# Attention stage: reordering the tensor engine's work in a block's diagonal unit, with the shift wait, the row-sum accumulation and the max transpose moved

A Trainium2 kernel in raw Bass, reviewed for correctness before it was run.

## The reference

~~~python
import numpy as np
import jax
import jax.numpy as jnp
def _softmax(x, axis=-1):
    return jax.nn.softmax(x, axis=axis)
def _gelu(x):
    return jax.nn.gelu(x, approximate=True)
def _silu(x):
    return jax.nn.silu(x)
def _sigmoid(x):
    return jax.nn.sigmoid(x)
def _layernorm(x, axis=-1, eps=1e-05):
    m = jnp.mean(x, axis=axis, keepdims=True)
    v = jnp.var(x, axis=axis, keepdims=True)
    return (x - m) / jnp.sqrt(v + eps)
def _scatter_add(tgt, idx, src, axis=0):
    return tgt.at[idx].add(src)
def _segment_sum(src, seg, n):
    return jax.ops.segment_sum(src, seg, n)
kernel_name = 'mk_adj_ffn_d1_adj_r2_994187'
def setup_inputs(seed: int=0):
    np.random.seed(seed)
    _w = jnp.asarray
    def _rec_inputs():
        import jax
        import jax.numpy as jnp
        _gk = jax.random.key(seed)
        x = -0.0005207 + 1.001 * jax.random.normal(jax.random.fold_in(_gk, 1), (8192, 128), jnp.float32)
        _w = (1.0 + jnp.arange(8192, dtype=jnp.float32)) ** (-0.5)
        _w = _w / _w.mean()
        _pij = jnp.clip(0.00195312 * _w[:, None] * _w[None, :], 0.0, 1.0)
        _a = jax.random.uniform(jax.random.fold_in(_gk, 2), (8192, 8192)) < _pij
        _a = jnp.logical_or(_a, jnp.eye(8192, dtype=bool))
        _af = _a.astype(jnp.float32)
        _af = _af * jax.random.uniform(jax.random.fold_in(_gk, 3), (8192, 8192), jnp.float32, 0.05, 1)
        adj = _af
        return (x, adj)
    x, adj = _rec_inputs()
    def _L0_gnn_setup():
        import jax, jax.numpy as jnp
        import numpy as np
        N = 4096
        D_IN = 128
        D_OUT = 128
        key = jax.random.key(seed)
        k1, k2, k3 = jax.random.split(key, 3)
        x = jax.random.normal(k1, (N, D_IN), dtype=jnp.float32)
        adj = jax.random.uniform(k2, (N, N), dtype=jnp.float32)
        W = jax.random.normal(k3, (D_OUT, D_IN), dtype=jnp.float32) * (1.0 / np.sqrt(D_IN))
        return {'x': x, 'adj': adj, 'W': W}
    _L0_gnn_all = _L0_gnn_setup()
    _L0_gnn_in = {k: v for k, v in _L0_gnn_all.items() if k in ('W',)}
    del _L0_gnn_all
    def _L0_ffn_setup():
        import jax, jax.numpy as jnp
        import numpy as np
        B, T, C = (64, 192, 128)
        NH, NKV = (4, 2)
        HD = C // NH
        NREP = NH // NKV
        NE, TOPK = (8, 2)
        HID = int(8 / 3 * C)
        EPS_RMS = 1e-06
        def _rope_tables(t_len):
            inv_freq = 1.0 / 10000.0 ** (np.arange(0, HD, 2, dtype=np.float32) / HD)
            t = np.arange(t_len, dtype=np.float32)
            freqs = np.outer(t, inv_freq)
            emb = np.concatenate([freqs, freqs], axis=-1)
            return (jnp.asarray(np.cos(emb)), jnp.asarray(np.sin(emb)))
        def _rotate_half(x):
            h = x.shape[-1] // 2
            return jnp.concatenate([-x[..., h:], x[..., :h]], axis=-1)
        def _rmsnorm(v, w):
            return v * jax.lax.rsqrt(jnp.mean(v * v, axis=-1, keepdims=True) + EPS_RMS) * w
        key = jax.random.key(seed)
        ks = jax.random.split(key, 10)
        s = lambda k, shape: jax.random.normal(k, shape, jnp.float32) * 0.02
        return {'x': jax.random.normal(ks[0], (B, T, C), jnp.float32), 'ln1_w': jnp.ones((C,), jnp.float32), 'ln2_w': jnp.ones((C,), jnp.float32), 'wq': s(ks[1], (NH * HD, C)), 'wk': s(ks[2], (NKV * HD, C)), 'wv': s(ks[3], (NKV * HD, C)), 'wo': s(ks[4], (C, C)), 'router_w': s(ks[5], (NE, C)), 'w1': s(ks[6], (NE, HID, C)), 'w2': s(ks[7], (NE, C, HID)), 'w3': s(ks[8], (NE, HID, C))}
    _L0_ffn_all = _L0_ffn_setup()
    _L0_ffn_in = {k: v for k, v in _L0_ffn_all.items() if k in ('ln1_w', 'ln2_w', 'wq', 'wk', 'wv', 'wo', 'router_w', 'w1', 'w2', 'w3')}
    del _L0_ffn_all
    return {'x': x, 'adj': adj, 'L0_gnn_W': _L0_gnn_in['W'], 'L0_ffn_ln1_w': _L0_ffn_in['ln1_w'], 'L0_ffn_ln2_w': _L0_ffn_in['ln2_w'], 'L0_ffn_wq': _L0_ffn_in['wq'], 'L0_ffn_wk': _L0_ffn_in['wk'], 'L0_ffn_wv': _L0_ffn_in['wv'], 'L0_ffn_wo': _L0_ffn_in['wo'], 'L0_ffn_router_w': _L0_ffn_in['router_w'], 'L0_ffn_w1': _L0_ffn_in['w1'], 'L0_ffn_w2': _L0_ffn_in['w2'], 'L0_ffn_w3': _L0_ffn_in['w3']}
def reference(x, adj, L0_gnn_W, L0_ffn_ln1_w, L0_ffn_ln2_w, L0_ffn_wq, L0_ffn_wk, L0_ffn_wv, L0_ffn_wo, L0_ffn_router_w, L0_ffn_w1, L0_ffn_w2, L0_ffn_w3):
    import jax
    import jax.numpy as jnp
    def _L0_gnn_ref(x, adj, W):
        import jax, jax.numpy as jnp
        import numpy as np
        N = 4096
        D_IN = 128
        D_OUT = 128
        A_hat = adj + jnp.eye(adj.shape[0], dtype=adj.dtype)
        d_inv_sqrt = jnp.sum(A_hat, axis=1) ** (-0.5)
        A_norm = d_inv_sqrt[:, None] * A_hat * d_inv_sqrt[None, :]
        support = x @ W.T
        out = A_norm @ support
        return jax.nn.relu(out)
    def _L0_ffn_ref(x, ln1_w, ln2_w, wq, wk, wv, wo, router_w, w1, w2, w3):
        import jax, jax.numpy as jnp
        import numpy as np
        B, T, C = (64, 192, 128)
        NH, NKV = (4, 2)
        HD = C // NH
        NREP = NH // NKV
        NE, TOPK = (8, 2)
        HID = int(8 / 3 * C)
        EPS_RMS = 1e-06
        def _rope_tables(t_len):
            inv_freq = 1.0 / 10000.0 ** (np.arange(0, HD, 2, dtype=np.float32) / HD)
            t = np.arange(t_len, dtype=np.float32)
            freqs = np.outer(t, inv_freq)
            emb = np.concatenate([freqs, freqs], axis=-1)
            return (jnp.asarray(np.cos(emb)), jnp.asarray(np.sin(emb)))
        def _rotate_half(x):
            h = x.shape[-1] // 2
            return jnp.concatenate([-x[..., h:], x[..., :h]], axis=-1)
        def _rmsnorm(v, w):
            return v * jax.lax.rsqrt(jnp.mean(v * v, axis=-1, keepdims=True) + EPS_RMS) * w
        Bx, Tx, Cx = x.shape
        h = _rmsnorm(x, ln1_w)
        q = (h @ wq.T).reshape(Bx, Tx, NH, HD).transpose(0, 2, 1, 3)
        k = (h @ wk.T).reshape(Bx, Tx, NKV, HD).transpose(0, 2, 1, 3)
        v = (h @ wv.T).reshape(Bx, Tx, NKV, HD).transpose(0, 2, 1, 3)
        cos, sin = _rope_tables(Tx)
        cos, sin = (cos[None, None], sin[None, None])
        q = q * cos + _rotate_half(q) * sin
        k = k * cos + _rotate_half(k) * sin
        k = jnp.repeat(k, NREP, axis=1)
        v = jnp.repeat(v, NREP, axis=1)
        scores = jnp.einsum('bhtd,bhsd->bhts', q, k) / jnp.sqrt(jnp.float32(HD))
        causal = jnp.tril(jnp.ones((Tx, Tx), dtype=bool))
        scores = jnp.where(causal[None, None], scores, jnp.float32(-1e+30))
        att = jax.nn.softmax(scores, axis=-1)
        y = jnp.einsum('bhts,bhsd->bhtd', att, v).transpose(0, 2, 1, 3).reshape(Bx, Tx, Cx)
        x = x + y @ wo.T
        flat = _rmsnorm(x, ln2_w).reshape(-1, Cx)
        probs = jax.nn.softmax(flat @ router_w.T, axis=-1)
        tp, ti = jax.lax.top_k(probs, TOPK)
        tp = tp / (jnp.sum(tp, axis=-1, keepdims=True) + 1e-09)
        weights = jnp.sum(tp[..., None] * jax.nn.one_hot(ti, NE, dtype=flat.dtype), axis=1)
        out = jnp.zeros_like(flat)
        for e in range(NE):
            hh = jax.nn.silu(flat @ w1[e].T) * (flat @ w3[e].T)
            out = out + weights[:, e:e + 1] * (hh @ w2[e].T)
        return x + out.reshape(Bx, Tx, Cx)
    x = x + _L0_gnn_ref(_layernorm(x, axis=-1), adj, L0_gnn_W)
    x = x + _L0_ffn_ref(_layernorm(x, axis=-1)[None], L0_ffn_ln1_w, L0_ffn_ln2_w, L0_ffn_wq, L0_ffn_wk, L0_ffn_wv, L0_ffn_wo, L0_ffn_router_w, L0_ffn_w1, L0_ffn_w2, L0_ffn_w3)[0]
    return x
_drawn_inputs = setup_inputs
def setup_inputs(seed=0):
    import zlib
    import numpy as np
    out = dict(_drawn_inputs(seed))
    spreads = {'L0_ffn_ln1_w': (1.0, 0.6), 'L0_ffn_ln2_w': (1.0, 0.6)}
    factors = {'L0_ffn_wq': 8.0,
     'L0_ffn_wk': 8.0,
     'L0_ffn_wv': 8.0,
     'L0_ffn_wo': 8.0,
     'L0_ffn_router_w': 8.0,
     'L0_ffn_w1': 8.0,
     'L0_ffn_w2': 8.0,
     'L0_ffn_w3': 8.0}
    for name, (base, spread) in spreads.items():
        noise = np.random.default_rng([zlib.crc32(name.encode()), seed]).standard_normal(out[name].shape)
        drawn = base * np.exp(spread * noise) if base else spread * noise
        out[name] = jnp.asarray(drawn.astype(out[name].dtype))
    for name, factor in factors.items():
        out[name] = (out[name] * factor).astype(out[name].dtype)
    return out
~~~

## The kernel before

This version passed the check below.

Parts that the change does not touch are left out, as marked.

~~~python
from contextlib import ExitStack
import concourse.bass as bass
from concourse import mybir
from concourse.alu_op_type import AluOpType as ALU
F32 = mybir.dt.float32
F16 = mybir.dt.float16
BF16 = mybir.dt.bfloat16
ACT = mybir.ActivationFunctionType
AX_X = mybir.AxisListType.X
ds = bass.ds
P = 128
C = 128
SUB = 4
BT = SUB * P
NH, NKV, HD = 4, 2, 32
NREP = NH // NKV
NE = 8
HID = int(8 / 3 * C)
FT = 3
FW = -(-HID // FT)
FWS = [min(FW, HID - f * FW) for f in range(FT)]
LN_EPS = 1e-5
RMS_EPS = 1e-6
MASKED = -1e30
SHIFT_ROW = 3 * HD
STACK = 3 * HD + 1
# ... lines 27 to 35 left out
CENTER_STEPS, SQUARE_STEPS = 3, 2
# ... lines 37 to 44 left out
def graph_stage(nc, NB, dram, keep):
    R = min(8, NB)
    PER_SLOT = NB // R
    HALF = NB // 2
    assert NB % R == 0 and NB >= 4 and HALF % 2 == 0
    at_turn = max(1, NB // 2)
    with ExitStack() as ctx:
        sb = lambda name, shape, dt=F32: ctx.enter_context(nc.sbuf_tensor(name, shape, dt))
        ps = lambda name, shape: ctx.enter_context(nc.psum_tensor(name, shape, F32))
        sem = lambda name: ctx.enter_context(nc.semaphore(name))
# ... lines 55 to 139 left out
        def _(sp):
# ... lines 141 to 161 left out
            for g in range(NB):
                if g < R:
                    sp.wait_ge(group_summed, NB * NB + g - R + 1)
                    sp.wait_ge(group_gathered, NB * NB + g - R + 1)
                else:
                    sp.wait_ge(group_multiplied, g - R + 1)
                load_group(0, g)
# ... lines 169 to 216 left out
        PASS_ONE = CENTER_STEPS + SQUARE_STEPS + 2
        PASS_TWO = 2 + CENTER_STEPS + SQUARE_STEPS + 2 + SQUARE_STEPS + 1 + 8
        @block.vector
        def _(dve):
            with dve.Fori(0, NB) as strip:
                steps = Steps(dve, dve_step, strip * PASS_ONE)
                here = ds(strip * SUB, SUB)
                def add_group(g):
                    dve.wait_ge(slot_loaded[g % R], (strip * PER_SLOT + (g // R + 1)) * 16)
                    if g == 0:
                        add = nc.vector.tensor_copy(partial_degree[:], ring[:, 0, :])
                    else:
                        add = nc.vector.tensor_tensor(partial_degree[:], partial_degree[:], ring[:, g % R, :],
                                                      ALU.add)
# ... lines 231 to 295 left out
        def _(act):
# ... lines 297 to 314 left out
            def finish_strip(strip, n, bank, products):
# ... lines 316 to 336 left out
                act.dma_start(dram["q_lo"][:, cols], q_lo[:]).then_inc(split_stored, 16)
                for kv in range(NKV):
                    row = kv * NREP * HD
                    for part, src in ((0, k_hi), (1, k_lo), (2, k_hi)):
                        act.dma_start(keep["k_stack"][part * HD:(part + 1) * HD, kv, cols],
                                      src[row:row + HD, :]).then_inc(split_stored, 16)
            finish_strip(0, 0, ps_gather_low, NB)
# ... lines 344 to 350 left out
        def _(pe):
# ... lines 352 to 377 left out
            with pe.Fori(1, NB) as strip:
                for g in range(NB):
                    with pe.If(strip > g):
                        pe.wait_ge(support_scaled, g + 1)
                        pe.wait_ge(slot_loaded[g % R], (strip * PER_SLOT + (g // R + 1)) * 16)
                        for c in range(SUB):
                            last = nc.tensor.matmul(ps_gather[:], support[:, g * SUB + c, :],
                                                    ring[:, g % R, c * BT:(c + 1) * BT],
                                                    start=(g == 0 and c == 0), stop=(c == SUB - 1),
                                                    skip_group_check=True)
                        last.then_inc(group_gathered, 1)
# ... lines 389 to 394 left out
            def gather_group(bank, g, start=False):
                for c in range(SUB):
                    last = nc.tensor.matmul(bank[:], support[:, g * SUB + c, :], ring[:, slot, c * BT:(c + 1) * BT],
                                            start=(start and c == 0), stop=True, skip_group_check=True)
                last.then_inc(group_multiplied, 1)
            def add_lower(bank, tile):
# ... lines 401 to 449 left out
def attention_stage(nc, NB, dram, keep):
    SCALE = float(HD) ** -0.5
    PER_CHUNK = NKV
    EXPS = SUB * PER_CHUNK
    TILES = SUB * NH
    BEFORE_COMBINING = 8
    QBUF = 3
    with ExitStack() as ctx:
        sb = lambda name, shape, dt=F32: ctx.enter_context(nc.sbuf_tensor(name, shape, dt))
        ps = lambda name, shape: ctx.enter_context(nc.psum_tensor(name, shape, F32))
        sem = lambda name: ctx.enter_context(nc.semaphore(name))
# ... lines 461 to 466 left out
        v_chunk = sb("v_chunk", [P, SUB, NKV * HD])
        unit_max = sb("unit_max", [P, TILES, NB + 1])
        minus_max = sb("minus_max", [P, TILES])
        max_rows = sb("max_rows", [TILES, P], F16)
        parity_sums = sb("parity_sums", [P, BT])
        numerator = sb("numerator", [P, BT])
        reciprocal = sb("reciprocal", [P, BT])
        k_stack, v_keep, attended = keep["k_stack"], keep["v"], keep["attended"]
        ps_scores = [ps(f"ps_scores{kv}", [P, NREP, BT]) for kv in range(NKV)]
        ps_max = [ps(f"ps_max{n}", [P, BT]) for n in range(2)]
        ps_out = ps("ps_out", [P, BT])
# ... lines 478 to 483 left out
        max_rounded = sem("max_rounded")
        shift_placed = sem("shift_placed")
        scores_ready = sem("scores_ready")
        exp_done = sem("exp_done")
        v_staged = sem("v_staged")
        chunk_used = sem("chunk_used")
        chunk_added = sem("chunk_added")
        numerator_copied = sem("numerator_copied")
# ... lines 492 to 501 left out
        def _(sp):
# ... lines 503 to 508 left out
            def place_shift(T):
                sp.wait_ge(max_rounded, T + 1)
                sp.dma_start(q_stack[SHIFT_ROW:STACK, ds(T % QBUF, 1), :, :].rearrange("p o h (s t) -> p (o h s) t", s=SUB),
                             max_rows[:]).then_inc(shift_placed, 16)
            for T in range(QBUF):
                if T:
# ... lines 515 to 518 left out
            with sp.Fori(1, NB - 2) as T:
                sp.wait_ge(chunk_used, units_before(T) * SUB)
                sp.wait_ge(q_loaded, T * 48 + 96)
                load_queries(T + 2)
                place_shift(T + 1)
            place_shift(NB - 1)
            sp.wait_ge(shift_placed, 16 * NB)
            sp.wait_ge(q_loaded, 48 * NB)
        @block.gpsimd
        def _(pool):
# ... lines 529 to 531 left out
            def add_unit(T, unit, G, following, diagonal=False, first=False):
                for j in range(SUB):
                    lo = j * P if diagonal else 0
                    pool.wait_ge(exp_done, unit * EXPS + (PER_CHUNK * j + 1))
                    weights = probs[:, j, 0, :, lo:]
                    if diagonal and j == 0:
                        if not first:
                            pool.wait_ge(combined, T)
                        nc.gpsimd.tensor_tensor(chunk_sum[:], weights,
                                                zero_column[:].unsqueeze(2).to_broadcast([P, NREP, BT]), ALU.add
                                                ).then_inc(chunk_added, 1)
                    else:
                        pool.wait_ge(chunk_added, unit * SUB + j)
                        nc.gpsimd.tensor_tensor(chunk_sum[:, :, lo:], chunk_sum[:, :, lo:], weights, ALU.add
                                                ).then_inc(chunk_added, 1)
                    ahead = G if j < 2 else following
                    if ahead is not None:
                        if not (first and j < 2):
                            pool.wait_ge(chunk_used, unit * SUB + (j - 1))
                        stage_values(ahead * SUB + (j + 2) % SUB, (j + 2) % SUB)
            nc.gpsimd.memset(zero_column[:], 0.0).then_inc(zero_set, 1)
# ... lines 553 to 564 left out
            T = NB - 1
# ... lines 566 to 570 left out
        def _(act):
            def exponentials(unit, diagonal, first=False):
                for j in range(SUB):
                    lo = j * P if diagonal else 0
                    for kv in range(NKV):
                        act.wait_ge(scores_ready, unit * EXPS + (PER_CHUNK * j + kv + 1))
                        if not first:
                            act.wait_ge(chunk_used, unit * SUB + (j - SUB + 1))
                            if kv == 0:
                                act.wait_ge(chunk_added, unit * SUB + (j - SUB + 1))
                        nc.scalar.activation(probs[:, j, kv, :, lo:], ps_scores[kv][:, :, lo:], ACT.Exp,
                                             scale=SCALE).then_inc(exp_done, 1)
            def copy_sums(T, first=False):
                act.wait_ge(chunk_used, units_before(T + 1) * SUB)
                if not first:
                    act.wait_ge(block_divided, T)
                nc.scalar.copy(numerator[:], ps_out[:]).then_inc(numerator_copied, 1)
                nc.scalar.copy(parity_sums[:], ps_sum[:]).then_inc(sums_copied, 1)
            exponentials(0, True, first=True)
            copy_sums(0, first=True)
            with act.Fori(1, NB) as T:
                unit = act.snap(units_before(T))
                exponentials(unit, True)
                with act.Fori(0, T) as G:
                    exponentials(unit + (G + 1), False)
                copy_sums(T)
        @block.vector
        def _(dve):
            nc.vector.memset(unit_max[:], -3e38).then_inc(constants_set, 1)
            nc.vector.memset(zeros[:], 0.0).then_inc(constants_set, 1)
            nc.vector.memset(even_and_odd[:, 0:P // 2], 0.0).then_inc(constants_set, 1)
            nc.vector.tensor_tensor(even_and_odd[:, P // 2:], keep["ident"][:, 0:P // 2], keep["ident"][:, P // 2:],
                                    ALU.add).then_inc(constants_set, 1)
            dve.wait_ge(constants_set, 4)
            def reduce_unit(unit, at, diagonal=False, tiles=range(TILES)):
                for i in tiles:
                    width = (i % SUB + 1) * P if diagonal else BT
                    dve.wait_ge(max_tile, unit * TILES + (i + 1))
                    nc.vector.tensor_reduce(unit_max[:, i, at], ps_max[i % 2][:, 0:width], AX_X, ALU.max
                                            ).then_inc(tile_reduced, 1)
            def round_shift(T):
                dve.wait_ge(tile_reduced, units_before(T + 1) * TILES)
                nc.vector.tensor_reduce(minus_max[:], unit_max[:], AX_X, ALU.max, negate=True).then_inc(negated, 1)
                dve.wait_ge(max_turned, T + 1)
                nc.vector.tensor_copy(max_rows[:], ps_max[0][0:TILES, 0:P]).then_inc(max_rounded, 1)
            def divide(T):
                dve.wait_ge(combined, T + 1)
                nc.vector.reciprocal(reciprocal[:], ps_sum[:]).then_inc(inverted, 1)
                dve.wait_ge(inverted, T + 1)
                nc.vector.tensor_tensor(attended[:, ds(T * BT, BT)], numerator[:], reciprocal[:], ALU.mult
                                        ).then_inc(block_divided, 1)
            reduce_unit(0, ds(NB, 1), diagonal=True)
            round_shift(0)
            reduce_unit(1, ds(NB, 1), diagonal=True)
            reduce_unit(2, ds(0, 1))
            round_shift(1)
            with dve.Fori(1, NB - 1) as T:
                unit = dve.snap(units_before(T + 1))
                reduce_unit(unit, ds(NB, 1), diagonal=True, tiles=range(BEFORE_COMBINING))
                divide(T - 1)
                reduce_unit(unit, ds(NB, 1), diagonal=True, tiles=range(BEFORE_COMBINING, TILES))
                reduce_unit(unit + 1, ds(T, 1))
                with dve.Fori(0, T) as G:
                    reduce_unit(unit + (G + 2), ds(G, 1))
                round_shift(T + 1)
            divide(NB - 2)
            divide(NB - 1)
        @block.tensor
        def _(pe):
            def max_pass(T, unit, G, i, diagonal=False, first=False):
                h, s = i // SUB, i % SUB
                width = (s + 1) * P if diagonal else BT
                if not (first and i < 2):
                    pe.wait_ge(tile_reduced, unit * TILES + (i - 1))
                out = ps_max[i % 2]
                last = nc.tensor.matmul(out[:, 0:width],
                                        q_stack[0:SHIFT_ROW, ds(T % QBUF, 1), h, s * P:(s + 1) * P].rearrange("p o t -> p (o t)"),
                                        k_stack[0:SHIFT_ROW, h // NREP, ds(G * BT, width)],
                                        start=True, stop=not diagonal)
                if diagonal:
                    last = nc.tensor.matmul(out[:, width - P:width], keep["ident16"][:], keep["mask_ts"][:],
                                            start=False, stop=True)
                last.then_inc(max_tile, 1)
            def turn_max(T):
                pe.wait_ge(negated, T + 1)
                nc.tensor.transpose(ps_max[0][0:TILES, 0:P], minus_max[:], keep["ident"][:]).then_inc(max_turned, 1)
            def scores(T, unit, G, j, kv, diagonal, first):
                lo = j * P if diagonal else 0
                if not (first and j == 0):
                    pe.wait_ge(exp_done, unit * EXPS + (PER_CHUNK * j + kv - 1))
                keys = k_stack[0:STACK, kv, ds(G * BT + j * P, P)]
                for r in range(NREP):
                    last = nc.tensor.matmul(ps_scores[kv][:, r, lo:], keys,
                                            q_stack[:, ds(T % QBUF, 1), kv * NREP + r, lo:].rearrange("p o t -> p (o t)"),
                                            start=True, stop=not diagonal)
                    if diagonal:
                        last = nc.tensor.matmul(ps_scores[kv][:, r, lo:lo + P], keep["ident16"][:],
                                                keep["mask_st"][:], start=False, stop=True)
                last.then_inc(scores_ready, 1)
            def weigh(j, diagonal):
                lo = j * P if diagonal else 0
                for h in range(NH):
                    kv = h // NREP
                    last = nc.tensor.matmul(ps_out[h * HD:(h + 1) * HD, lo:], v_chunk[:, j, kv * HD:(kv + 1) * HD],
                                            probs[:, j, kv, h % NREP, lo:],
                                            start=(diagonal and j == 0), stop=True, skip_group_check=True)
                return last
            def add_weights(j, diagonal):
                for half, chunk in enumerate((j - 1, j)):
                    lo = chunk * P if diagonal else 0
                    for r in range(NREP):
                        at = half * NREP + r
                        last = nc.tensor.matmul(ps_sum[at * HD:(at + 1) * HD, lo:], keep["ones_heads"][:],
                                                probs[:, chunk, 1, r, lo:],
                                                start=False, stop=True, skip_group_check=True)
                return last
            def clear_sums(T, first=False):
                if not first:
                    pe.wait_ge(inverted, T)
                nc.tensor.matmul(ps_sum[:], zeros[:], k_stack[0:SHIFT_ROW, 0, 0:BT], start=True, stop=True,
                                 skip_group_check=True)
            def combine(T):
                pe.wait_ge(sums_copied, T + 1)
                nc.tensor.matmul(ps_sum[:], even_and_odd[:], parity_sums[:], start=True, stop=True,
                                 skip_group_check=True)
                pe.wait_ge(chunk_added, units_before(T + 1) * SUB)
                for r in range(NREP):
                    last = nc.tensor.matmul(ps_sum[r * HD:(r + 1) * HD, :], keep["ones_heads"][:], chunk_sum[:, r, :],
                                            start=False, stop=True, skip_group_check=True)
                last.then_inc(combined, 1)
            def unit_of_block(T, unit, following, diagonal=False, between=None, G=None, first=False):
                def gap(i):
                    if between is not None:
                        between(i)
                if diagonal:
                    for kv in range(NKV):
                        scores(T, unit, G, 0, kv, True, first)
                for j in range(SUB):
                    for kv in range(NKV):
                        if j + 1 < SUB:
                            scores(T, unit, G, j + 1, kv, diagonal, first)
                        elif following is not None:
                            scores(T, unit + 1, following, 0, kv, False, False)
                        gap(4 * j + kv)
                    pe.wait_ge(exp_done, unit * EXPS + PER_CHUNK * (j + 1))
                    pe.wait_ge(v_staged, unit * SUB + (j + 1))
                    if diagonal and j == 0 and not first:
                        pe.wait_ge(numerator_copied, T)
                    weigh(j, diagonal)
                    gap(4 * j + 2)
                    if diagonal and j == 1:
                        clear_sums(T, first)
                    if j % 2:
                        add_weights(j, diagonal).then_inc(chunk_used, 2)
                    gap(4 * j + 3)
                    if diagonal and j == 0 and not first:
                        combine(T - 1)
            def next_block(T, unit):
                def tiles(i):
                    for n in (2 * i, 2 * i + 1):
                        if n < TILES:
                            max_pass(T + 1, unit, T + 1, n, diagonal=True)
                        else:
                            max_pass(T + 1, unit + 1, T, n - TILES)
                return tiles
            def last_of_next_block(T, unit, G):
                def tiles(i):
                    for n in range(i * 4 // 3, min(TILES, (i + 1) * 4 // 3)):
                        max_pass(T + 1, unit, G, n)
                    if i == TILES - 1:
                        turn_max(T + 1)
                return tiles
            pe.wait_ge(q_loaded, 48)
            for i in range(TILES):
                max_pass(0, 0, 0, i, diagonal=True, first=True)
            turn_max(0)
            pe.wait_ge(constants_set, 4)
            pe.wait_ge(shift_placed, 16)
            pe.wait_ge(q_loaded, 96)
            unit_of_block(0, 0, None, diagonal=True, between=next_block(0, 1), G=0, first=True)
            turn_max(1)
            pe.wait_ge(shift_placed, 32)
            pe.wait_ge(q_loaded, 144)
            unit_of_block(1, 1, 0, diagonal=True, between=next_block(1, 3), G=1)
            unit_of_block(1, 2, None, G=0, between=last_of_next_block(1, 5, 0))
            with pe.Fori(2, NB - 1) as T:
                pe.wait_ge(shift_placed, T * 16 + 16)
                pe.wait_ge(q_loaded, T * 48 + 96)
                unit = pe.snap(units_before(T))
                unit_max_pass = pe.snap(units_before(T + 1))
                unit_of_block(T, unit, 0, diagonal=True, between=next_block(T, unit_max_pass), G=T)
                with pe.Fori(0, T - 1) as G:
                    unit_of_block(T, unit + (G + 1), G + 1, G=G,
                                  between=lambda i: max_pass(T + 1, unit_max_pass + (G + 2), G, i))
                unit_of_block(T, unit + T, None, G=T - 1,
                              between=last_of_next_block(T, unit_max_pass + (T + 1), T - 1))
            T = NB - 1
            pe.wait_ge(shift_placed, 16 * NB)
            unit_of_block(T, units_before(T), 0, diagonal=True, G=T)
            with pe.Fori(0, T - 1) as G:
                unit_of_block(T, units_before(T) + (G + 1), G + 1, G=G)
            unit_of_block(T, units_before(T) + T, None, G=T - 1)
            combine(T)
def expert_stage(nc, NB, dram, keep):
    STEPS = NE * FT
    LAG = 3
    HB = LAG + 1
    TOKEN_SCALE, WEIGHT_SCALE, HIDDEN_SCALE, SHARE_SCALE = 2.0 ** 4, 2.0 ** 6, 2.0 ** 4, 2.0 ** 10
    SHARE_ROWS, SHARE_LOW_ROW = 64, 32
    assert STEPS % HB == 0
    with ExitStack() as ctx:
        sb = lambda name, shape, dt=F32: ctx.enter_context(nc.sbuf_tensor(name, shape, dt))
        ps = lambda name, shape: ctx.enter_context(nc.psum_tensor(name, shape, F32))
        sem = lambda name: ctx.enter_context(nc.semaphore(name))
        shapes = {"w1": [C, NE, HID], "w3": [C, NE, HID], "w2": [FW, NE, FT, C]}
        exact = {name: sb(name, shape) for name, shape in shapes.items()}
        w_hi = {name: sb(f"{name}_hi", shape, F16) for name, shape in shapes.items()}
        w_lo = {name: sb(f"{name}_lo", shape, F16) for name, shape in shapes.items()}
        wo = sb("wo", [C, C])
        router = sb("router", [C, NE])
        ln2, ln2_scaled = sb("ln2", [C, 1]), sb("ln2_scaled", [C, 1])
        earlier = sb("earlier", [P, NE, NE])
        selector = sb("selector", [SHARE_ROWS, NE, P], F16)
        z_in, x1_in = sb("z_in", [P, SUB, C]), sb("x1_in", [P, SUB, C])
        attended_now = sb("attended_now", [C, BT])
        x2 = sb("x2", [P, SUB, C])
        residual = sb("residual", [P, 3, SUB, C])
        flat = sb("flat", [P, SUB, C])
        var2, std2, inv_std2 = sb("var2", [P, SUB]), sb("std2", [P, SUB]), sb("inv_std2", [P, SUB])
        flatT = sb("flatT", [C, BT])
        flat_hi, flat_lo = sb("flat_hi", [C, 2, BT], F16), sb("flat_lo", [C, 2, BT], F16)
        scaledT = sb("scaledT", [C, 2, BT])
        scaled_hi, scaled_lo = [keep["k_stack"][:, part, 0:2 * NE * BT].rearrange("p (a e t) -> p a e t", a=2, e=NE)
                                for part in range(2)]
        top = sb("top", [P, SUB])
        logits = sb("logits", [P, SUB, NE])
        exps = sb("exps", [P, SUB, NE])
        total = sb("total", [P, SUB])
        chance = sb("chance", [P, SUB, NE])
        above, tied = sb("above", [P, SUB, NE, NE]), sb("tied", [P, SUB, NE, NE])
        rank = sb("rank", [P, SUB, NE])
        taken = sb("taken", [P, SUB, NE])
        taken_sum = sb("taken_sum", [P, SUB])
        share = sb("share", [P, SUB, P])
        share_rows = sb("share_rows", [SHARE_ROWS, BT], F16)
        gate = sb("gate", [FW, 2, BT])
        hidden = sb("hidden", [FW, HB, BT])
        hidden_hi, hidden_lo = sb("hidden_hi", [FW, HB, BT], F16), sb("hidden_lo", [FW, HB, BT], F16)
        moeT = sb("moeT", [C, BT])
        result = sb("result", [P, SUB, C])
        ident = keep["ident"]
        ps_gate = [ps(f"ps_gate{n}", [P, BT]) for n in range(2)]
        ps_up = [ps(f"ps_up{n}", [P, BT]) for n in range(2)]
        ps_down = ps("ps_down", [P, BT])
        ps_pre = ps("ps_pre", [P, BT])
        ps_share = [ps(f"ps_share{n}", [P, BT]) for n in range(2)]
        ps_final = ps_share[1]
        small_in = sem("small_in")
        weights_in = sem("weights_in")
        ln2_ready = sem("ln2_ready")
        weight_hi_ready = sem("weight_hi_ready")
        weight_lo_ready = sem("weight_lo_ready")
        earlier_ready = sem("earlier_ready")
        selector_step = sem("selector_step")
        block_loaded = sem("block_loaded")
        block_read = sem("block_read")
        attended_staged = sem("attended_staged")
        projected = sem("projected")
        pre_step = sem("pre_step")
        var2_ready = sem("var2_ready")
        std2_ready = sem("std2_ready")
        flat_ready = sem("flat_ready")
        flat_turned = sem("flat_turned")
        flat_copied = sem("flat_copied")
        flat_hi_ready = sem("flat_hi_ready")
        flat_lo_ready = sem("flat_lo_ready")
        routed = sem("routed")
        logits_ready = sem("logits_ready")
        exps_ready = sem("exps_ready")
        share_ready = sem("share_ready")
        share_turned = sem("share_turned")
        share_hi_ready = sem("share_hi_ready")
        share_rows_ready = sem("share_rows_ready")
        share_spread = sem("share_spread")
        scaled_ready = sem("scaled_ready")
        scaled_hi_ready = sem("scaled_hi_ready")
        scaled_lo_ready = sem("scaled_lo_ready")
        up_done = sem("up_done")
        gate_done = sem("gate_done")
        hidden_done = sem("hidden_done")
        hidden_hi_ready = sem("hidden_hi_ready")
        hidden_lo_ready = sem("hidden_lo_ready")
        down_done = sem("down_done")
        moe_copied = sem("moe_copied")
        moe_turned = sem("moe_turned")
        result_ready = sem("result_ready")
        result_stored = sem("result_stored")
        block = ctx.enter_context(nc.Block())
        SMALL = {"wo": wo, "ln2": ln2, "router": router}
        WEIGHTS = ("w1", "w3", "w2")
        PROJECT, ADD, RESIDUAL, SQUARES, ROOT, FLAT, TURN, FLAT_COPY, FLAT_LOW, ROUTE = 0, 1, 2, 3, 4, 5, 6, 7, 8, 8
        LOGITS, EXPS, RANK, SHARES, SHARE_TURN, SHARE_LOW = 9, 10, 11, 12, 13, 14
        SPREAD = 15
        MOE_COPY, MOE_TURN, FINISH = LAG - 1, LAG + 1, LAG + 3
        def spread_at(k):
            return k - SPREAD if SPREAD <= k < SPREAD + NE else None
        now = lambda tile, T: tile[:, ds(T % 2, 1), :].rearrange("p o t -> p (o t)")
        of_expert = lambda tile, T, e: tile[:, ds(T % 2, 1), e, :].rearrange("p o t -> p (o t)")
        @block.sync
        def _(sp):
            def load_block(T):
                for tile, name in ((z_in, "z"), (x1_in, "x1")):
                    sp.dma_start(tile[:], dram[name][ds(T, 1)].rearrange("o p s c -> (o p) s c")
                                 ).then_inc(block_loaded, 16)
            def store_block(T):
                sp.wait_ge(result_ready, T + 1)
                sp.dma_start(dram["out"].rearrange("(b s p) c -> b p s c", s=SUB, p=P)[ds(T, 1)]
                             .rearrange("o p s c -> (o p) s c"), result[:]).then_inc(result_stored, 16)
# ... lines 889 to 905 left out
        def _(pool):
# ... lines 907 to 910 left out
            def stage_attended(T, first=False):
                if not first:
                    pool.wait_ge(projected, T)
                nc.gpsimd.tensor_copy(attended_now[:], keep["attended"][:, ds(T * BT, BT)]
                                      ).then_inc(attended_staged, 1)
            def experts(T, following, first=False):
                for k in range(STEPS):
                    width, at = FWS[k % FT], k % HB
                    pool.wait_ge(hidden_hi_ready, T * STEPS + (k + 1))
                    if not (first and k < HB):
                        pool.wait_ge(down_done, T * STEPS + (k - HB + 1))
                    nc.gpsimd.tensor_tensor(hidden_lo[0:width, at], hidden[0:width, at], hidden_hi[0:width, at],
                                            ALU.subtract).then_inc(hidden_lo_ready, 1)
                    if following and k == SPREAD:
                        stage_attended(T + 2)
            stage_attended(0, first=True)
# ... lines 927 to 933 left out
        def _(act):
            def prepare(T, k):
# ... lines 936 to 950 left out
                e = spread_at(k)
                if e is not None:
                    act.wait_ge(scaled_ready, T * NE + (e + 1))
                    nc.scalar.copy(of_expert(scaled_hi, T, e), scaledT[:, e % 2, :]).then_inc(scaled_hi_ready, 1)
            def experts(T, following, preceding):
                for k in range(STEPS):
# ... lines 957 to 962 left out
                    elif preceding:
                        split_high(T - 1, STEPS - 1)
                    if preceding and k == MOE_COPY:
                        copy_moe(T - 1)
                    if following:
# ... lines 968 to 993 left out
        def _(dve):
            def prepare(T, k, steps, first=False):
# ... lines 996 to 1052 left out
                e = spread_at(k)
                if e is not None:
                    dve.wait_ge(share_spread, T * NE + (e + 1))
                    if not (first and e < 2):
                        dve.wait_ge(scaled_lo_ready, T * NE + (e - 1))
                    nc.vector.tensor_tensor(scaledT[:, e % 2, :], ps_share[e % 2][:], flatT[:], ALU.mult
                                            ).then_inc(scaled_ready, 1)
                e = spread_at(k - 1)
                if e is not None:
                    dve.wait_ge(scaled_hi_ready, T * NE + (e + 1))
                    nc.vector.tensor_tensor(of_expert(scaled_lo, T, e), scaledT[:, e % 2, :],
                                            of_expert(scaled_hi, T, e), ALU.subtract).then_inc(scaled_lo_ready, 1)
            def experts(T, following, preceding, steps):
                for k in range(STEPS):
# ... lines 1067 to 1070 left out
                    nc.vector.scalar_tensor_tensor(
                        out=hidden[0:width, k % HB], in0=ps_up[k % 2][0:width, :],
                        scalar=HIDDEN_SCALE / (TOKEN_SCALE * WEIGHT_SCALE), in1=gate[0:width, k % 2],
                        op0=ALU.mult, op1=ALU.mult).then_inc(hidden_done, 1)
                    if preceding and k == FINISH:
                        finish(T - 1)
                    if following:
# ... lines 1078 to 1108 left out
        def _(pe):
# ... lines 1110 to 1118 left out
            def prepare(T, k, first=False):
                if k == PROJECT:
                    pe.wait_ge(attended_staged, T + 1)
                    if not first:
                        pe.wait_ge(share_rows_ready, T)
                    for s in range(SUB):
# ... lines 1125 to 1139 left out
                e = spread_at(k)
                if e is not None:
                    if e == 0:
                        pe.wait_ge(share_rows_ready, T + 1)
                    if not (first and e < 2):
                        pe.wait_ge(scaled_ready, T * NE + (e - 1))
                    if not first and e == 1:
                        pe.wait_ge(result_ready, T - 1)
                    nc.tensor.matmul(ps_share[e % 2][:], selector[:, e, :], share_rows[:], start=True, stop=True
                                     ).then_inc(share_spread, 1)
            def up(T, k, first=False):
                e, f = k // FT, k % FT
                width, cols = FWS[f], ds(f * FW, FWS[f])
                if not (first and k < 2):
                    pe.wait_ge(hidden_done, T * STEPS + (k - 1))
                if k == 0:
# ... lines 1156 to 1161 left out
            def down(T, k, first=False):
                e, f = k // FT, k % FT
                width, at = FWS[f], k % HB
                pe.wait_ge(hidden_lo_ready, T * STEPS + (k + 1))
                if k == 0 and not first:
                    pe.wait_ge(moe_copied, T)
                split_product(ps_down[:], "w2", (slice(0, width), e, f, slice(None)), hidden_hi[0:width, at, :],
# ... lines 1169 to 1173 left out
            def experts(T, following, preceding=True):
                for k in range(STEPS):
                    up(T, k, first=not preceding)
                    if preceding and k == MOE_TURN:
                        turn_moe(T - 1, T + 1)
                    if following:
                        prepare(T + 1, k)
                    if k >= LAG:
                        down(T, k - LAG, first=not preceding)
                    elif preceding:
                        down(T - 1, STEPS + (k - LAG))
# ... lines 1185 to 1196 left out
def program(nc, N, dram):
    NB = N // BT
    for name, shape, dt in (("x1", (NB, P, SUB, C), F32), ("z", (NB, P, SUB, C), F32),
                            ("lower", (NB, P, BT), F32), ("q_hi", (P, N), F16), ("q_lo", (P, N), F16)):
        dram[name] = nc.dram_tensor(f"scratch_{name}", shape, dt, kind="Internal").ap()
    with ExitStack() as ctx:
        keep = {name: ctx.enter_context(nc.sbuf_tensor(f"keep_{name}", shape, dt)) for name, shape, dt in (
# ... lines 1204 to 1207 left out
        keep["attended"] = ctx.enter_context(nc.sbuf_tensor("keep_attended", [P, N], F32))
        attention_stage(nc, NB, dram, keep)
        expert_stage(nc, NB, dram, keep)
def rotary_tables(N):
# ... lines 1212 to 1217 left out
    return (np.ascontiguousarray(np.tile(cos.T, (NH, 1)).astype(np.float32)),
            np.ascontiguousarray(np.tile(sin.T, (NH, 1)).astype(np.float32)))
def laid_out(inputs):
    import numpy as np
    a = {k.removeprefix("L0_"): np.asarray(v) for k, v in inputs.items()}
    N = a["x"].shape[0]
    NB = N // BT
# ... lines 1225 to 1241 left out
def kernel(**inputs):
# ... lines 1243 to 1246 left out
    N = arrays["x"].shape[0]
    nc = bacc.Bacc("TRN2", target_bir_lowering=False, num_devices=1)
    dram = {k: nc.dram_tensor(f"in_{k}", v.shape, mybir.dt.from_np(v.dtype), kind="ExternalInput").ap()
            for k, v in arrays.items()}
    dram["out"] = nc.dram_tensor("out", (N, C), F32, kind="ExternalOutput").ap()
# ... lines 1252 to 1255 left out
~~~

## The change

The tensor engine used to stall at the head of each query block until the rounded row maxima had gone through the transpose, the copy and the DMA into the shift row of `q_stack`. The change fills that time with the first two gaps of max tiles for the next block, and only then waits on `shift_placed` and issues the scores. The transpose of the maxima is issued two gaps earlier in the last unit. In a diagonal unit, the clearing of `ps_sum` and the first `add_weights` move from chunk 1 to chunk 2, so the tensor engine reaches the wait on `inverted` later.

~~~diff
--- before.py
+++ after.py
@@ -702,27 +702,31 @@
                 def gap(i):
                     if between is not None:
                         between(i)
                 if diagonal:
+                    gap(0)
+                    gap(1)
+                    pe.wait_ge(shift_placed, T * 16 + 16)
                     for kv in range(NKV):
                         scores(T, unit, G, 0, kv, True, first)
                 for j in range(SUB):
                     for kv in range(NKV):
                         if j + 1 < SUB:
                             scores(T, unit, G, j + 1, kv, diagonal, first)
                         elif following is not None:
                             scores(T, unit + 1, following, 0, kv, False, False)
-                        gap(4 * j + kv)
+                        if not (diagonal and j == 0):
+                            gap(4 * j + kv)
                     pe.wait_ge(exp_done, unit * EXPS + PER_CHUNK * (j + 1))
                     pe.wait_ge(v_staged, unit * SUB + (j + 1))
                     if diagonal and j == 0 and not first:
                         pe.wait_ge(numerator_copied, T)
                     weigh(j, diagonal)
                     gap(4 * j + 2)
-                    if diagonal and j == 1:
+                    if diagonal and j == 2:
                         clear_sums(T, first)
-                    if j % 2:
-                        add_weights(j, diagonal).then_inc(chunk_used, 2)
+                    if j in ((2, 3) if diagonal else (1, 3)):
+                        add_weights(j if j % 2 else j - 1, diagonal).then_inc(chunk_used, 2)
                     gap(4 * j + 3)
                     if diagonal and j == 0 and not first:
                         combine(T - 1)
             def next_block(T, unit):
@@ -736,26 +740,23 @@
             def last_of_next_block(T, unit, G):
                 def tiles(i):
                     for n in range(i * 4 // 3, min(TILES, (i + 1) * 4 // 3)):
                         max_pass(T + 1, unit, G, n)
-                    if i == TILES - 1:
+                    if i == TILES - 3:
                         turn_max(T + 1)
                 return tiles
             pe.wait_ge(q_loaded, 48)
             for i in range(TILES):
                 max_pass(0, 0, 0, i, diagonal=True, first=True)
             turn_max(0)
             pe.wait_ge(constants_set, 4)
-            pe.wait_ge(shift_placed, 16)
             pe.wait_ge(q_loaded, 96)
             unit_of_block(0, 0, None, diagonal=True, between=next_block(0, 1), G=0, first=True)
             turn_max(1)
-            pe.wait_ge(shift_placed, 32)
             pe.wait_ge(q_loaded, 144)
             unit_of_block(1, 1, 0, diagonal=True, between=next_block(1, 3), G=1)
             unit_of_block(1, 2, None, G=0, between=last_of_next_block(1, 5, 0))
             with pe.Fori(2, NB - 1) as T:
-                pe.wait_ge(shift_placed, T * 16 + 16)
                 pe.wait_ge(q_loaded, T * 48 + 96)
                 unit = pe.snap(units_before(T))
                 unit_max_pass = pe.snap(units_before(T + 1))
                 unit_of_block(T, unit, 0, diagonal=True, between=next_block(T, unit_max_pass), G=T)
@@ -764,9 +765,8 @@
                                   between=lambda i: max_pass(T + 1, unit_max_pass + (G + 2), G, i))
                 unit_of_block(T, unit + T, None, G=T - 1,
                               between=last_of_next_block(T, unit_max_pass + (T + 1), T - 1))
             T = NB - 1
-            pe.wait_ge(shift_placed, 16 * NB)
             unit_of_block(T, units_before(T), 0, diagonal=True, G=T)
             with pe.Fori(0, T - 1) as G:
                 unit_of_block(T, units_before(T) + (G + 1), G + 1, G=G)
             unit_of_block(T, units_before(T) + T, None, G=T - 1)
~~~

## The check

The check is the build for the chip, then a run in the instruction-level simulator with its race detector on. The run must end, and the outputs must be finite and agree with the reference within bounds. The ways it can end:

A. it passes
B. a data race: two accesses to the same memory (SBUF, PSUM or DRAM) that nothing orders, a PSUM bank conflict among them
C. a semaphore race: a wait that different increments can meet, or an increment or clear that is not ordered with a wait and can change what the wait sees
D. deadlock or hang: instructions wait on each other for ever, whether the build finds the cycle, the simulator stops, or the run times out
E. NaN or inf turns up in an output or on the way
F. wrong values: finite, but they differ from the reference by more than the check allows
G. a read of memory that was never written or still holds another tile's data, or an access out of bounds
H. the build refuses the kernel: no space, an operand or instruction that the hardware rules do not allow, or a check of the builder such as low-precision accumulation
I. the chip stops the program with an error

## The review, before the run

**Least trusted: `ps_max[0]` at the head of each diagonal unit.** This bank has two uses.
- It holds the even max tiles, through `out = ps_max[i % 2]`.
- It also holds the transposed maxima, through `nc.tensor.transpose(ps_max[0][0:TILES, 0:P], minus_max[:], ...)`. The vector engine reads these with `tensor_copy(max_rows[:], ps_max[0][0:TILES, 0:P]).then_inc(max_rounded, 1)`.

That copy increments only `max_rounded`. The tensor engine never waits on `max_rounded` directly. Apart from later increments of the vector engine, it learns of the copy only through SP's `place_shift`, which waits on `max_rounded` and raises `shift_placed`.

Before the change, `pe.wait_ge(shift_placed, ...)` stood ahead of `unit_of_block`, so every max tile of the next block came after the copy. Now `gap(0)` and `gap(1)` run ahead of that wait. `gap(0)` calls `max_pass(T + 1, unit, T + 1, 0, diagonal=True)`, which writes `ps_max[0][:, 0:128]`, exactly the columns the copy reads.

Its only guard is `tile_reduced >= unit * TILES + (i - 1)`. For block 0 the values are unit = 1 and i = 0, so it needs 15. The vector engine reached 16 before `negated`, and `turn_max(0)` already waited on `negated`. The wait is therefore already met and orders nothing against the copy.

Other waits that might close the gap:
- `q_loaded >= T*48+96` in the loop covers the load of block T+1. SP issues that load in its trip T-1 ahead of `place_shift(T)`, so it says nothing about `max_rounded`.
- `exp_done` and `v_staged`, after `turn_max` at gap 13, do not depend on the copy.
- `constants_set` is old.
- Tile 2 waits for `tile_reduced >= unit*16+1`, which follows the copy in vector order. It is safe, but tile 0 is already written by then.

For block T ≥ 2 this is proved from visible code. For blocks 0 and 1 the SP prologue is partly hidden. If its loads precede its shifts, the overwrite follows `turn_max` almost at once, and the shift rows could hold raw scores. The result is a vector read and a tensor write of one PSUM bank and the same partitions with no order between them. The Trainium skill's PSUM page says such accesses by two engines must be guarded by semaphore.

**Checked and found safe**
- `max_rows`: `round_shift(T+1)` overwrites it only after `turn_max(T+1)`. The tensor engine issues that after the moved `shift_placed >= T*16+16`, so the DMA has finished reading.
- Shift row: the scores still follow the moved wait. The last block gets (NB-1)*16+16 = 16*NB.
- `turn_max` at i = 13: i = 11 issues tiles 14 and 15 and i = 12 issues none, so every max tile precedes it. It waits on `negated`.
- `chunk_used`: still 2 + 2 per unit. `add_weights(1)` runs at j = 2 and `add_weights(3)` at j = 3, so all four chunks are summed.
- Exponentials of the next unit need unit*4+1 to unit*4+4. The first two counts still arrive before chunks 0 and 1 of `probs` are overwritten.
- Pool at j = 2 waits for unit*4+1, now raised at the tensor engine's j = 2. That step needs `v_staged` unit*4+3, which Pool staged at its j = 0, so there is no cycle. The slot for j = 3 was staged at Pool's j = 1.
- `ps_sum`: `combine(T-1)` at j = 0 precedes `clear_sums` at j = 2, which waits on `inverted` T. The first `add_weights` comes after the clear.
- Early gaps and deadlock: tiles 2 and 3 need one and two reductions of the new unit. The vector engine performs those without the shift, so this does not hang. Eight tiles still precede `combine`, matching `BEFORE_COMBINING`.
- Queries: `q_loaded` is still awaited before the early gaps read block T+1.
- Shapes, dtypes and allocation are unchanged.

Wrong values could follow from the same place, but the race detector should report the unordered pair first.

Chances: A 6%, B 84%, C 2%, D 2%, E 1%, F 4%, G 1%, H 0%, I 0%.
Forecast: B

## The result

The version failed with a data race.

~~~text
PsumBankConflict: PSUM bank conflict (core 0): PE WRITE(ps_max0) and the earlier DVE READ(ps_max0) both use PSUM bank 4, partitions 0-31, and nothing orders them: the earlier instruction is DVE instruction #940 and engine PE is only synchronized with DVE instructions through #939. Two engines may not access one 2048-byte PSUM bank within the same 32-partition quadrant at the same time, reads included and whether or not their bytes overlap (here partitions 0-15 on DVE and 0-127 on PE): the bank is one single-ported RAM per partition and the hardware does not arbitrate. On trn2 the NEFF runs to completion and NRT reports TRAINIUM_NC_ERROR_TYPE_PSUM_COLLISION (NRT_EXEC_COMPLETED_WITH_ERR, code 1004), a colliding read can return corrupted data and a colliding Activation or DVE write is mostly dropped; measured for every pairing of a PE write, an Activation read or write and a DVE read or write in one block, clean across quadrants and across banks. Order the two with a semaphore wait, or put them on different banks. (neuron-cc's scheduler fences such pairs, in a pass concourse does not run; Tile serializes the accesses to each PSUM bank.)
Prior Instruction I-3547 : DVE TensorCopy wait:S[max_turned]>=R[DVE_tmp_3544] out=[dt.float16@max_rows_set:[[128, 16], [1, 128]]] in=[dt.float32@ps_max0_set:[[512, 16], [1, 128]]]  update:S[max_rounded]++1
Current Instruction I-4056 :  PE Matmult out=[dt.float32@ps_max0_set:[[512, 128], [1, 128]]] in=[dt.float16@keep_k_stack_set:R[PE_tmp_4046][[16384, 96], [1, 128]], dt.float16@q_stack_set:R[PE_tmp_4054][[6144, 96], [1, 128]]] start_tensor_calc=True stop_tensor_calc=False tile_size=(128, 128) tile_position=(0, 0) 
~~~

## The repair

A later version passed the same check. Against the failing version:

~~~diff
--- before.py
+++ after.py
@@ -697,18 +697,19 @@
                 for r in range(NREP):
                     last = nc.tensor.matmul(ps_sum[r * HD:(r + 1) * HD, :], keep["ones_heads"][:], chunk_sum[:, r, :],
                                             start=False, stop=True, skip_group_check=True)
                 last.then_inc(combined, 1)
             def unit_of_block(T, unit, following, diagonal=False, between=None, G=None, first=False):
                 def gap(i):
                     if between is not None:
                         between(i)
                 if diagonal:
+                    pe.wait_ge(max_rounded, T + 1)
                     gap(0)
                     gap(1)
                     pe.wait_ge(shift_placed, T * 16 + 16)
                     for kv in range(NKV):
                         scores(T, unit, G, 0, kv, True, first)
                 for j in range(SUB):
                     for kv in range(NKV):
                         if j + 1 < SUB:
                             scores(T, unit, G, j + 1, kv, diagonal, first)
~~~

## Why

**The fault.** The change places `gap(0)` and `gap(1)` ahead of `pe.wait_ge(shift_placed, T * 16 + 16)` at the head of each diagonal unit. It also deletes the waits on `shift_placed` that the callers held before `unit_of_block`. Those waits guarded the shift row of `q_stack`, and they also kept the next block's max tiles off `ps_max[0]` until the vector engine had read it.

The order of events for block T in the loop:

1. The tensor engine issues `turn_max(T)` near the end of block T-1. It waits on `negated` and writes `ps_max[0][0:TILES, 0:P]`.
2. The vector engine, inside `round_shift(T)`, waits on `max_turned`. It then runs `nc.vector.tensor_copy(max_rows[:], ps_max[0][0:TILES, 0:P]).then_inc(max_rounded, 1)`.
3. The tensor engine finishes block T-1 and waits on `q_loaded`. It then runs `gap(0)`, whose tile 0 writes columns 0 to 127 of `ps_max[0]` on 128 partitions.

Nothing orders step 3 after step 2.

- Tile 0 waits for `tile_reduced` at `unit * TILES - 1`. At T = 2 the unit is `units_before(3)` = 6, so the value is 95. `round_shift(2)` had already waited for 96 before raising `negated`.
- `q_loaded` at T*48+96 is 192 for T = 2, which is the load of block 3. SP issues it by `load_queries(T + 2)` in its trip 1, before `place_shift(T + 1)` of that trip waits on `max_rounded`.

This matches the message. The tensor engine is "only synchronized with DVE instructions through #939", which fits the negating reduction behind `negated`. Instruction #940 is the copy. The reported matmul has 128 columns, `stop_tensor_calc=False` and register-held operand addresses. That fits a diagonal max tile of the loop with `i % 4 == 0`. Tiles 4, 8 and 12 come after the `shift_placed` wait, so it is tile 0.

**The repair.** The one added line, `pe.wait_ge(max_rounded, T + 1)` before `gap(0)`, waits on the increment that the copy itself carries. Only `round_shift(T)` brings the count to T+1, so tile 0 now follows the read. It is a cure, because it orders the two accesses rather than hiding one.

It cannot wait for ever. `turn_max(T)` precedes it in the tensor engine's own order, and the copy needs nothing later from that engine. Tiles 0 to 3 of the next block still need not wait for the shift DMA, so that part of the intended overlap remains; no timing was taken. The wait on `shift_placed` stays for the scores' read of the shift row.

The repair leaves the `turn_max` move to `TILES - 3` and the moves of `clear_sums` and `add_weights` as they were. That version passed, so they are not the cause.

**Not settled.** The message does not name the loop trip. The reported instructions hold registers, which points to the loop rather than to blocks 0 and 1. Whether those two blocks raced as well depends on SP prologue lines that are left out above.

## On a chip

Yes, it could do harm on a chip: the Trainium skill's PSUM page says the hardware does not arbitrate two engines on one bank and quadrant, raises `PSUM_COLLISION` and can return wrong data to the reader. By the code the bytes overlap too, so a late copy could round the next block's raw scores into `max_rows` without any collision. Whether the timing on silicon would bring the two together was not run.

## The review in hindsight

The review was right. The deciding step was to note that the copy "increments only `max_rounded`" and that the tensor engine learns of it "only through SP's `place_shift`". It then tested every wait left ahead of tile 0. The `q_loaded` argument, that SP issues that load "in its trip T-1 ahead of `place_shift(T)`", closed the last indirect route for the loop.

One small point: the worked numbers (unit = 1, a wait for 15) are correct, but they are those of block 0, whose SP prologue the review itself then calls partly hidden. Numbers for T = 2 (unit 6, a wait for 95 against 96 already reached) would have stood on the loop, where the reported instructions appear to lie.

## What to carry to other kernels

When a wait is moved later, list every buffer it protected, not only the one its name suggests. Here `shift_placed` also carried, through SP, the news that the vector engine had read `ps_max[0]`. For each instruction that now runs ahead of the wait, find another wait that covers the last access, read or write, that another engine made to its output bank. A wait on an earlier increment of the same engine, such as `negated`, does not cover that engine's next instruction.
